# A change to a kernel

A Trainium2 kernel in raw Bass. Each change is traced through the code before it is run; then its result is given, and at the end why.

## The inputs

From the reference program:

~~~python
kernel_name = 'mk_sandwich_d1_jaxref_r4_b2c2d7'
_drawn_inputs = setup_inputs
def setup_inputs(seed: int=0):
    np.random.seed(seed)
    _w = jnp.asarray
    def _L0_attn_setup():
        import jax, jax.numpy as jnp
        import numpy as np
        import math
        B, T, D = (4, 1024, 512)
        H = 16
        HD = D // H
        L = 64
        K_TOP = 4
        key = jax.random.key(seed)
        ks = jax.random.split(key, 10)
        lim = 1.0 / math.sqrt(D)
        u = lambda k, shape: jax.random.uniform(k, shape, jnp.float32, -lim, lim)
        return {'hidden_states': jax.random.normal(ks[0], (B, T, D), jnp.float32), 'Wq': u(ks[1], (D, D)), 'bq': u(ks[2], (D,)), 'Wk': u(ks[3], (D, D)), 'bk': u(ks[4], (D,)), 'Wv': u(ks[5], (D, D)), 'bv': u(ks[6], (D,)), 'Wo': u(ks[7], (D, D)), 'bo': u(ks[8], (D,)), 'latent_keys': jax.random.normal(ks[9], (L, D), jnp.float32) * 0.1}
    _L0_attn_in = _L0_attn_setup()
    def _L0_ffn_setup():
        import jax, jax.numpy as jnp
        import numpy as np
        D_MODEL = 512
        D_EXPERT = 2048
        EPS = 1e-08
        def ternary_quant(w):
            scale = jnp.mean(jnp.abs(w)) + EPS
            q = jnp.clip(jnp.round(w / scale), -1.0, 1.0) * scale
            return w + jax.lax.stop_gradient(q - w)
        key = jax.random.key(seed)
        k_x, k_up, k_gate, k_down = jax.random.split(key, 4)
        std_in = 1.0 / np.sqrt(D_MODEL)
        std_exp = 1.0 / np.sqrt(D_EXPERT)
        return {'x': jax.random.normal(k_x, (4, 512, D_MODEL), dtype=jnp.float32), 'W_up': jax.random.normal(k_up, (D_EXPERT, D_MODEL), dtype=jnp.float32) * std_in, 'W_gate': jax.random.normal(k_gate, (D_EXPERT, D_MODEL), dtype=jnp.float32) * std_in, 'W_down': jax.random.normal(k_down, (D_MODEL, D_EXPERT), dtype=jnp.float32) * std_exp}
    _L0_ffn_in = _L0_ffn_setup()
    _d = {'L0_attn_hidden_states': _L0_attn_in['hidden_states'], 'L0_attn_Wq': _L0_attn_in['Wq'], 'L0_attn_bq': _L0_attn_in['bq'], 'L0_attn_Wk': _L0_attn_in['Wk'], 'L0_attn_bk': _L0_attn_in['bk'], 'L0_attn_Wv': _L0_attn_in['Wv'], 'L0_attn_bv': _L0_attn_in['bv'], 'L0_attn_Wo': _L0_attn_in['Wo'], 'L0_attn_bo': _L0_attn_in['bo'], 'L0_attn_latent_keys': _L0_attn_in['latent_keys'], 'L0_ffn_W_up': _L0_ffn_in['W_up'], 'L0_ffn_W_gate': _L0_ffn_in['W_gate'], 'L0_ffn_W_down': _L0_ffn_in['W_down']}
    _x0 = _d['L0_attn_hidden_states']
    _d['L0_attn_hidden_states'] = jax.random.normal(jax.random.fold_in(jax.random.key(seed), 1), (2, 2048, 512), dtype=_x0.dtype)
    del _x0
    return _d
def setup_inputs(seed=0):
    import zlib
    import numpy as np
    out = dict(_drawn_inputs(seed))
    spreads = {}
    factors = {'L0_attn_bq': 3.303}
    for name, (base, spread) in spreads.items():
        noise = np.random.default_rng([zlib.crc32(name.encode()), seed]).standard_normal(out[name].shape)
        drawn = base * np.exp(spread * noise) if base else spread * noise
        out[name] = jnp.asarray(drawn.astype(out[name].dtype))
    for name, factor in factors.items():
        out[name] = (out[name] * factor).astype(out[name].dtype)
    return out
~~~

## The kernel

This version passes the check below. Parts that the changes do not touch are left out, as marked.

~~~python
from contextlib import ExitStack
import concourse.bass as bass
from concourse import mybir
ALU = mybir.AluOpType
ACT = mybir.ActivationFunctionType
AX = mybir.AxisListType
F32 = mybir.dt.float32
F16 = mybir.dt.float16
U32 = mybir.dt.uint32
RMAX = bass.bass_isa.ReduceOp.max
RADD = bass.bass_isa.ReduceOp.add
P = 128
D = 512
KD = D // P
H = 16
# ... lines 16 to 20 left out
TT = 4
CH = TT * P
PADS = 8 - TOPK
LW = NL + PADS
# ... lines 25 to 35 left out
NPIECE = 8
# ... lines 37 to 53 left out
    before = [] if kind == "first" else [("WO", -1, t) for t in range(TT)]
# ... lines 55 to 57 left out
def build(nc, x, Wq, Wv, Wo, small, bo, Wu, Wg, Wd, out):
    NCH = x.shape[0] * x.shape[1] // CH
    with ExitStack() as ctx:
        def sb(name, shape, dt=F32):
            return ctx.enter_context(nc.sbuf_tensor(name, shape, dt))
        def sem(name):
            return ctx.enter_context(nc.semaphore(name))
# ... lines 65 to 74 left out
        x_in = sb("x_in", [P, TT, D])
# ... lines 76 to 81 left out
        Lr = sb("Lr", [P, H, LW])
        PT = sb("PT", [P, 2, 8, CH], F16)
# ... lines 84 to 139 left out
        ring = ctx.enter_context(nc.psum_tensor("ring", [P, 4, CH], F32))
# ... lines 141 to 144 left out
        x_in_loaded = csem("x_in_loaded", 16)
# ... lines 146 to 148 left out
        xn1_ready = sem("xn1_ready")
        x_hi, x_lo, x_t = sem("x_hi"), sem("x_lo"), [sem(f"x_t{s}") for s in range(2)]
        x0_t = [sem(f"x0_t{t}") for t in range(TT)]
# ... lines 152 to 154 left out
        l_done, l_ready = sem("l_done"), sem("l_ready")
# ... lines 156 to 160 left out
        vw_done, a32_ready, a_hi, a_lo = sem("vw_done"), sem("a32_ready"), sem("a_hi"), sem("a_lo")
# ... lines 162 to 178 left out
        w_loaded = [sem(f"w_loaded{n}") for n in range(24)]
# ... lines 180 to 183 left out
        asum_done, tot_ready, tota_ready, tern_step = (sem(n) for n in ("asum_done", "tot_ready", "tota_ready", "tern_step"))
        tern_scale, own_asum = sem("tern_scale"), sem("own_asum")
        rounded, tern_ready = sem("rounded"), sem("tern_ready")
# ... lines 187 to 189 left out
        FREED = {"Q": (q32_ready, KD), "L": (l_ready, 8),
                 "VW": (a32_ready, KD), "WO": (y_ready, TT)}
        def wait(eng, s, c, per, n):
            v = c * per + max(n, 0)
            if not isinstance(v, int) or v > 0:
                eng.wait_ge(s, v)
        hT32 = hT[:, :, :, :].rearrange("p s e t -> p (s e t)").bitcast(F32)
        pt32 = PT[:, :, :, :].rearrange("p s j t -> p (s j t)").bitcast(F32)
# ... lines 198 to 203 left out
        latL_in = small_in[:, 0:LATL]
        latV_in = small_in[:, LATL:LATL + LATV]
        bqc = small_in[:, LATL + LATV:LATL + LATV + KD]
# ... lines 207 to 221 stand in the diff
            w, q = n // NPIECE, n % NPIECE
            if w < 2:
                return (tu, tg)[w][:, :, 256 * q:256 * q + 256]
# ... lines 225 to 231 stand in the diff
        def residual(is_last):
            return x_in if is_last else x1
        def split_buffers(kind, c, t):
            if kind == "first" and c == 0:
                return (qaT[t // 2][:, :, :].rearrange("p k t -> p (k t)").bitcast(F32)[:, (t % 2) * D:(t % 2 + 1) * D],
                        PT[:, 0, 2 * t:2 * t + 2, :].rearrange("p k t -> p (k t)"))
            if kind == "first":
                return Lb[:, t % 2, 0:D // NL, 0:NL], out_buf[t % 2].bitcast(F16)
            return xn[:, :], halves[:, t % 2, :]
        def prob_halves(kind, t):
            if kind == "first" and t == 1:
                return row[:, :, :].rearrange("p a d -> p (a d)").bitcast(F16).rearrange("p (s d) -> p s d", s=2)
# ... lines 244 to 252 left out
        def chunk(v, c):
            return v[c] if isinstance(c, int) else v[bass.ds(c, 1)].rearrange("a p t d -> (a p) t d")
        plans = {kind: ring_plan(kind) for kind in ("first", "second", "mid", "last", "tail")}
        def bodies(eng, body):
            body(0, "first", True, False, True)
            body(1, "second", True, True, True)
# ... lines 259 to 263 left out
        POOL_LO = ("first", "second")
        block = ctx.enter_context(nc.Block())
        @block.sync
        def _(sp):
            def load_ffn(w, W, *pieces):
                for q in pieces:
                    sp.dma_start(stages[w][q], W[q]).then_inc(w_loaded[NPIECE * w + q], 16)
            def transpose_rows(dst, t, src, done):
                sp.dma_start_transpose(dst[:, :, :, t * P:(t + 1) * P].rearrange("p s k t -> p (s k) t"),
                                       src).then_inc(done, 16)
            for t in range(TT):
                sp.dma_start(x_in[:, t, :], xv[0, :, t, :]).then_inc(x0_loaded[t], 16)
# ... lines 276 to 279 left out
            for t in range(TT):
                sp.wait_ge(x_lo, t + 1)
                transpose_rows(XT, t, split_buffers("first", 0, t)[1], x0_t[t])
# ... lines 283 to 289 stand in the diff
                def s1(t):
                    wait(sp, x_lo, i + 1, TT, t + 1)
                    sp.sem_inc(own_wait_sp, 1)
# ... lines 293 to 295 left out
                def t2(c, t):
# ... lines 297 to 300 left out
                    if kind == "first" and t == 0:
                        sp.wait_ge(tern_ready, after_tern(0, 8))
                    transpose_rows(X1T, t, halves[:, t % 2, :], x1_t[t % 2])
                def pt(t):
                    wait(sp, p_lo, i, TT, t + 1)
                    sp.sem_inc(own_wait_sp, 1)
                    wait(sp, vw_done, i, KD, 0)
                    sp.sem_inc(own_wait_sp, 1)
                    sp.dma_start_transpose(PT[:, :, :, t * P:(t + 1) * P].rearrange("p s k t -> p (s k) t"),
                                           prob_halves(kind, t).rearrange("p s d -> p (s d)")).then_inc(p_t, 16)
                def out(t):
                    wait(sp, out_ready, i - 1, TT, t + 1)
                    sp.dma_start(chunk(ov, i - 1)[:, t, :], out_buf[t % 2]).then_inc(out_stored[t], 16)
                def reload(t):
                    if t == TT - 1:
                        wait(sp, kept, i - 1, 1, 1)
                    else:
# ... lines 318 to 339 stand in the diff
                    s1(1)
                    t2(0, 0)
# ... lines 342 to 349 stand in the diff
                if att:
# ... lines 351 to 362 stand in the diff
                        out(t)
                        if nxt:
                            reload(t)
                if nxt:
                    for t in range(TT):
                        s1(t)
                if ffn and nxt:
# ... lines 370 to 374 left out
                if ffn and not nxt:
# ... lines 376 to 382 left out
        def _(pe):
            def body(i, kind, att, ffn, nxt):
# ... lines 385 to 403 left out
                def q(m):
# ... lines 405 to 408 left out
                    project(0, ring[:, bank, :], m, True).then_inc(q_done, 1)
                def q_half(m, h):
                    if m == 0:
                        for t in (2 * h, 2 * h + 1):
                            pe.wait_ge(x0_t[t], 16)
                    if h == 1:
                        pe.wait_ge(qa32_ready, m + 1)
                    project(0, ring[:, m, :], m, True, half_cols(h)).then_inc((qa_done, q_done)[h], 1)
                def logits(*tiles):
                    if kind != "first":
                        banks = {(t, b): ring[:, bank_of("L", 0, 2 * t + b), :] for t in tiles for b in range(2)}
                    elif 0 in tiles:
                        banks = {(t, b): ug[:, 2 * t + b, :] for t in tiles for b in range(2)}
                    else:
                        wait(pe, q32_ready, i, KD, KD)
                        banks = {(t, b): ring[:, 2 * t + b - 4, :] for t in tiles for b in range(2)}
                    banks = {k: v.rearrange("p (a s q l) -> p a s q l", a=2, s=2, q=2) for k, v in banks.items()}
                    if kind == "first" and 0 in tiles:
                        pe.wait_ge(latL_split[1], 1)
                    for g in range(KD):
                        if kind == "first":
                            wait(pe, qa_lo if 0 in tiles else q_lo, i, KD, g + 1)
                        elif 0 in tiles:
                            wait(pe, q_lo, i, KD, g + 1)
                        for t in tiles:
                            for n, (a, c) in enumerate(((0, 0), (0, 1), (1, 0))):
                                for b in range(2):
                                    rows = slice(64 * b, 64 * b + 64)
                                    last = pe.matmul(banks[t, b][:, g // 2, :, g % 2, :], qaT[a][rows, g, t * P:(t + 1) * P],
                                                     latL[c][rows, g, :].rearrange("p (s l) -> p s l", s=2),
                                                     start=(n == 0), stop=(n == 2))
                                    if g == KD - 1 and n == 2:
                                        last.then_inc(l_done, 1)
                def v(m):
                    if kind == "first":
                        wait(pe, l_ready, i, 8, m + 1)
# ... lines 445 to 447 left out
                    else:
                        bank = ring[:, bank_of("VW", 0, m), :]
# ... lines 450 to 452 left out
                def weigh_half(h):
# ... lines 454 to 456 left out
                    for a in range(2):
                        for n, (b, c) in enumerate(((0, 0), (0, 1), (1, 0))):
                            for r in range(4):
                                for s in range(2):
                                    rows = slice(64 * s, 64 * s + 64)
                                    last = pe.matmul(ug[32 * r:32 * r + 32, 2 * a + s, half_cols(h)], latV[b][rows, 4 * a + r, :],
                                                     PT[rows, c, 4 * a + r, half_cols(h)], start=False, stop=(n == 2), skip_group_check=True)
                                    if n == 2 and r == 3:
                                        last.then_inc((va_done, vw_done)[h], 1)
                def weigh(a):
# ... lines 467 to 470 left out
                    for n, (b, c) in enumerate(((0, 0), (0, 1), (1, 0))):
                        for r in range(4):
                            for s in range(2):
# ... lines 474 to 476 left out
                                if n == 2 and r == 3:
                                    last.then_inc(vw_done, 1)
                def wo(t):
                    bank = bank_of("WO", 0, t)
                    if kind == "first":
                        wait(pe, l_ready, i, 8, 6 if t < 2 else 8)
# ... lines 483 to 495 left out
                def upgate(e, half=None):
                    if kind == "second" and e == 0 and not half:
                        wait(pe, a32_ready, j, KD, KD)
                    if kind == "second" and e % 2 == 0 and not half:
                        pe.wait_ge(tern_ready, after_tern(e // 2, NPIECE + e // 2))
# ... lines 501 to 515 left out
                def down(t):
                    wait(pe, h32_ready, j, NE, NE - 1 if t < 2 else NE)
                    if kind == "second" and t == 0:
                        pe.wait_ge(tern_ready, len(TERN_ORDER))
# ... lines 520 to 526 left out
                if kind == "first":
# ... lines 528 to 530 left out
                    logits(0, 1)
                    for m in range(1, KD):
                        q_half(m, 1)
                    logits(2, 3)
# ... lines 535 to 538 left out
                        wo(2 * h)
                        wo(2 * h + 1)
                    return
# ... lines 542 to 548 stand in the diff
                for e in range(2, NE):
                    if att and e == 2:
                        logits(0, 1)
                    upgate(e)
                    if att and e in logits_after:
                        logits(2 + logits_after.index(e))
                if att:
# ... lines 556 to 558 left out
                    if nxt:
# ... lines 560 to 564 left out
                    down(2 if nxt else 1)
# ... lines 566 to 575 left out
        def _(act):
            def body(i, kind, att, ffn, nxt):
                plan = plans[kind]
                j = i - 1
                def s1_rows(c, t):
# ... lines 581 to 592 left out
                    act.activation(rows, wide(x_in[:, t, :], rows), ACT.Identity, scale=rs1[:, t:t + 1],
                                   bias=nb1[:, t:t + 1]).then_inc(xn1_ready, 1)
                    wait(act, xn1_ready, i + c, TT, t + 1)
# ... lines 596 to 603 left out
                    act.activation(wide(half[:, 0:D], rows), rows, ACT.Copy).then_inc(x_hi, 1)
                def t2_rows(c, t):
# ... lines 606 to 608 left out
                    elif kind == "first":
                        act.wait_ge(asum_done, ASUM_ACT.index(2 * NPIECE - 1) + 1)
                    elif nxt:
# ... lines 612 to 621 left out
                    elif nxt:
# ... lines 623 to 625 left out
                    act.activation(halves[:, t % 2, 0:D], xn[:, :], ACT.Copy).then_inc(x1_hi, 1)
                def weights_hi(w):
                    act.wait_ge(scales, 1 if w == 0 else 2)
                    for k in range(KD):
                        act.activation(wT[w][0][:, k, :], (raw_q, raw_v, raw_o)[w][:, k * D:(k + 1) * D], ACT.Copy,
                                       scale=up[:, WSCALE[w]:WSCALE[w] + 1]).then_inc(wt_hi[w], 1)
                def latL_hi():
                    act.activation(latL[0][:, :, :].rearrange("p g c -> p (g c)"), latL_in, ACT.Copy, scale=up[:, 1:2]).then_inc(latL_split[0], 1)
                def latV_hi():
                    act.activation(latV[0][:, :, :].rearrange("p j d -> p (j d)"), latV_in, ACT.Copy, scale=up[:, 2:3]).then_inc(latV_split[0], 1)
                def abs_sum(n):
                    act.wait_ge(w_loaded[n], 16)
# ... lines 638 to 644 stand in the diff
                    act.activation(matrix(n), source(n), ACT.Sign, bias=nmagic[:, 0:1]).then_inc(tern_ready, 1)
                def q_half(m, h):
                    done, f32, hi, lo = (qa_done, qa32_ready, qa_hi, qa_lo) if h == 0 else (q_done, q32_ready, q_hi, q_lo)
# ... lines 648 to 651 left out
                    act.activation(p32[:, m % 2, cols], ring[:, m, cols], ACT.Identity,
# ... lines 653 to 655 left out
                def vw_half(m, h):
                    done, f32, hi, lo = (va_done, va32_ready, va_hi, va_lo) if h == 0 else (vw_done, a32_ready, a_hi, a_lo)
# ... lines 658 to 667 left out
                def q(m):
# ... lines 669 to 673 left out
                    act.activation(p32[:, m % 2, :], ring[:, plan[("Q", 0, m)][0], :], ACT.Identity,
# ... lines 675 to 678 left out
                def logits(*tiles):
                    for t in tiles:
                        for b in range(2):
                            wait(act, l_done, i, 8, 2 * t + b + 1)
                            if b == 0:
                                wait(act, p_ready, i, TT, t - 1)
                            if kind == "first":
                                bank = ug[:, 2 * t + b, :] if t < 2 else ring[:, 2 * t + b - 4, :]
                            else:
                                bank = ring[:, plan[("L", 0, 2 * t + b)][0], :]
                            act.activation(Lb[:, t % 2, :, :].rearrange("p (a b c) l -> p a b c l", a=2, b=2)[:, :, b, :, 0:NL],
                                           bank.rearrange("p (a c l) -> p a c l", a=2, c=4),
                                           ACT.Copy, scale=clo[:, 0:1]).then_inc(l_ready, 1)
                def exp4(t):
                    wait(act, d4_ready, i, TT, t + 1)
                    act.activation(d4[:, t % 2, :, :], d4[:, t % 2, :, :], ACT.Exp).then_inc(e4_ready, 1)
                def exps(t):
                    wait(act, shifted, i, TT, t + 1)
                    act.activation(Lb[:, t % 2, :, 0:NL], Lb[:, t % 2, :, 0:NL], ACT.Exp).then_inc(e_ready, 1)
                def probs_hi(t):
                    wait(act, p_ready, i, TT, t + 1)
                    if kind == "first" and t == 1:
                        act.wait_ge(latV_split[1], 1)
                        wait(act, scales, 0, 1, 2)
                    elif t:
                        wait(act, p_t, i, 16 * TT, 16 * t)
                    for s in range(2):
                        if t == 0 and ffn:
                            wait(act, x1_t[s], i - 1, 32, 32)
                    act.activation(prob_halves(kind, t)[:, 0, :], Pb, ACT.Copy, scale=1.0 if kind in POOL_LO else PS).then_inc(p_hi, 1)
                def vw(m):
                    wait(act, vw_done, i, KD, m + 1)
# ... lines 711 to 737 left out
                if kind == "first":
# ... lines 739 to 745 left out
                    logits(0)
# ... lines 747 to 749 left out
                    logits(1)
                    weights_hi(1)
                    exp4(0)
                    latV_hi()
                    abs_sum(2)
                    exps(0)
                    weights_hi(2)
                    abs_sum(3)
                    probs_hi(0)
# ... lines 759 to 769 stand in the diff
                    abs_sum(9)
                    exps(2)
                    for m in range(KD):
                        vw_half(m, 0)
                    probs_hi(2)
                    exp4(3)
                    abs_sum(10)
                    abs_sum(11)
                    exps(3)
                    abs_sum(12)
                    abs_sum(13)
                    probs_hi(3)
                    s1_rows(1, 0)
                    s1_rows(1, 1)
                    abs_sum(14)
                    abs_sum(15)
                    sign(0)
# ... lines 787 to 789 left out
                    sign(8)
# ... lines 791 to 793 left out
                    sign(1)
                    sign(9)
                    sign(4)
                    sign(12)
# ... lines 798 to 801 left out
                        t2_rows(-1, 2 + m)
                if kind == "second":
                    sign(2)
# ... lines 805 to 816 stand in the diff
                        if e:
                            hidden_hi(e - 1)
                    if not att:
                        continue
                    if e == 1:
                        logits(0, 1)
                    if e == 1 and nxt:
                        keep_residual()
                    for n in SIGN_AT.get(e, ()) if late else ():
                        sign(n)
                    for q in SUM_AT.get(e, ()) if late else ():
                        abs_sum(2 * NPIECE + q)
                    if e in exp4_at:
                        exp4(exp4_at.index(e))
                    if e in exps_at:
                        exps(exps_at.index(e))
                    if e in probs_at:
                        probs_hi(probs_at.index(e))
                    if e in logits_at:
                        logits(2 + logits_at.index(e))
# ... lines 837 to 847 stand in the diff
                    probs_hi(3)
                if ffn:
                    f_rows(0)
                if nxt:
# ... lines 852 to 857 left out
                if nxt:
# ... lines 859 to 869 left out
                if not nxt:
                    f_rows(2)
                if ffn and not nxt:
# ... lines 873 to 875 left out
        def _(pool):
# ... lines 877 to 882 left out
            def rstd(dst, src, width, var_ready, c, per, n, done):
                wait(pool, var_ready, c, per, n)
                pool.tensor_tensor(dst, src, nh[:, 0:width], ALU.pow).then_inc(done, 1)
# ... lines 886 to 893 left out
            def x0_lo(t):
                pool.wait_ge(x_hi, t + 1)
                rows, half = split_buffers("first", 0, t)
                pool.tensor_tensor(half[:, D:2 * D], rows, half[:, 0:D], ALU.subtract).then_inc(x_lo, 1)
            def body(i, kind, att, ffn, nxt):
# ... lines 899 to 914 left out
                def probs_lo(t):
                    wait(pool, p_hi, i, TT, t + 1)
                    half = prob_halves(kind, t)
                    pool.tensor_tensor(half[:, 1, :], Pb, half[:, 0, :], ALU.subtract).then_inc(p_lo, 1)
# ... lines 919 to 921 left out
                def shift(t):
                    wait(pool, replaced, i, TT, t + 1)
                    buf = Lb[:, t % 2, :, 0:NL]
                    pool.tensor_tensor(buf, buf, v8[:, t % 2, :, 0:1].broadcast_to([P, H, NL]), ALU.subtract).then_inc(shifted, 1)
                def normalise(t):
                    wait(pool, recip_ready, i, TT, t + 1)
                    wait(pool, p_raw, i, TT, t + 1)
                    wait(pool, p_lo, i, TT, t)
                    pool.tensor_tensor(Pb.rearrange("p (h l) -> p h l", h=H), Lb[:, t % 2, :, 0:NL],
                                       r4[:, t % 2, :].rearrange("p (h a) -> p h a", a=1).broadcast_to([P, H, NL]),
                                       ALU.mult).then_inc(p_ready, 1)
# ... lines 933 to 947 left out
                def s1_lo(c, t):
                    wait(pool, x_hi, i + c, TT, t + 1)
                    rows, half = split_buffers(kind, c, t)
                    pool.tensor_tensor(wide(half[:, D:2 * D], rows), rows, wide(half[:, 0:D], rows), ALU.subtract).then_inc(x_lo, 1)
                def rstd_f(t):
                    rstd(rsf[:, t % 2:t % 2 + 1], vaf[:, t % 2:t % 2 + 1], 1, f_var, j, TT, t + 1, f_rstd)
                if kind == "first":
# ... lines 955 to 965 left out
                    shift(0)
                    normalise(0)
                    shift(1)
                    probs_lo(0)
                    normalise(1)
                    probs_lo(1)
                    shift(2)
                    all_sum(0)
                    normalise(2)
                    for m in range(KD):
                        low_a_half(m, 0)
                    shift(3)
                    probs_lo(2)
                    ln1_rstd_of(1)
                    normalise(3)
                    rstd_y(0)
                    probs_lo(3)
# ... lines 983 to 995 left out
                    rstd_x(0, 3)
                    return
# ... lines 998 to 1005 stand in the diff
                    if not att:
                        continue
                    if e in shift_at:
                        shift(shift_at.index(e))
# ... lines 1010 to 1022 stand in the diff
                if nxt:
                    ln1_rstd_of(i + 1)
                if att:
                    normalise(3)
                if late:
                    probs_lo(3)
# ... lines 1029 to 1031 left out
                if nxt:
# ... lines 1033 to 1039 left out
                if nxt:
# ... lines 1041 to 1048 left out
                if nxt:
# ... lines 1050 to 1058 left out
                if not nxt:
# ... lines 1060 to 1063 left out
                if ffn and nxt:
# ... lines 1065 to 1069 left out
        def _(dve):
            def maxima(src, loaded, col):
                dve.wait_ge(loaded, 16)
                dve.tensor_reduce(mx[:, col:col + 1], src, AX.X, ALU.max, apply_absolute_value=True).then_inc(mx_ready, 1)
# ... lines 1074 to 1090 left out
            def abs_sum(n):
                dve.wait_ge(w_loaded[n], 16)
                dve.tensor_reduce(asum[:, n:n + 1], stages[n // NPIECE][n % NPIECE], AX.X, ALU.add, apply_absolute_value=True).then_inc(own_asum, 1)
            def tern_total(w):
                pieces = range(NPIECE * w, NPIECE * w + NPIECE)
                dve.wait_ge(asum_done, max(ASUM_ACT.index(n) + 1 for n in pieces if n in ASUM_ACT))
                if w == 0:
                    dve.wait_ge(own_asum, len(ASUM_DVE))
                dve.reduce_sum(tot[:, w:w + 1], asum[:, NPIECE * w:NPIECE * w + NPIECE], AX.X).then_inc(tot_ready, 1)
            def tern_scale_of(w):
                dve.wait_ge(tota_ready, w + 1)
                dve.tensor_scalar(sw[:, w:w + 1], tota[:, w:w + 1], 1.0 / (E * D), QEPS, ALU.mult, ALU.add).then_inc(tern_step, 1)
                dve.wait_ge(tern_step, w + 1)
                if w == 0:
                    dve.tensor_scalar(cu[:, :], sw[:, 0:1], 0.5 / XS, None, ALU.mult)
# ... lines 1106 to 1112 stand in the diff
                dve.tensor_scalar(src, src, iw[:, w:w + 1], MAGIC, ALU.mult, ALU.add).then_inc(rounded, 1)
            def ffn_scales():
                dve.tensor_tensor(cf[:, 0:1], sw[:, 0:1], sw[:, 1:2], ALU.mult).then_inc(tern_step, 1)
# ... lines 1116 to 1121 left out
            def body(i, kind, att, ffn, nxt):
                plan = plans[kind]
                j = i - 1
                def ln1_stat(c):
                    if kind != "first" or c:
                        wait(dve, x_in_loaded, i + c - 1, 16, 16)
                    for t in range(TT):
                        if kind == "first" and c == 0:
                            dve.wait_ge(x0_loaded[t], 16)
                        last = dve.bn_stats(st1[:, t, :], x_in[:, t, :])
# ... lines 1132 to 1143 left out
                def s1_lo(c, t):
                    wait(dve, x_hi, i + c, TT, t + 1)
                    rows, half = split_buffers(kind, c, t)
                    dve.tensor_tensor(half[:, D:2 * D], rows, half[:, 0:D], ALU.subtract).then_inc(x_lo, 1)
# ... lines 1148 to 1165 left out
                def t2_lo(c, t):
                    wait(dve, x1_hi, i + c, TT, t + 1)
                    dve.tensor_tensor(halves[:, t % 2, D:2 * D], xn[:, :], halves[:, t % 2, 0:D], ALU.subtract).then_inc(x1_lo, 1)
# ... lines 1169 to 1176 left out
                def maxes(t, b):
                    wait(dve, l_ready, i, 8, 2 * t + b + 1)
                    if b == 0:
                        wait(dve, shifted, i, TT, t - 1)
                    dve.sem_inc(own_wait, 1)
                    for h in (8 * a + 4 * b + c for a in range(2) for c in range(4)):
                        last = dve.max(v8[:, t % 2, h, :], Lb[:, t % 2, h, 0:NL])
                    if b:
                        last.then_inc(top8, 1)
                def slots(t):
                    wait(dve, top8, i, TT, t + 1)
                    dve.memset(v8[:, t % 2, :, TOPK:8], PAD).then_inc(v8_ready, 1)
                    wait(dve, recip_ready, i, TT, t - 1)
                    dve.tensor_tensor(d4[:, t % 2, :, :], v8[:, t % 2, :, 0:TOPK],
                                      v8[:, t % 2, :, 0:1].broadcast_to([P, H, TOPK]), ALU.subtract).then_inc(d4_ready, 1)
                def replace(t, b):
                    wait(dve, v8_ready, i, TT, t + 1)
                    wait(dve, p_raw, i, TT, t)
                    if ffn and t == 0 and b == 0:
                        for o in (2, 3):
                            wait(dve, out_stored[o], j, 16, 0)
                    dve.sem_inc(own_wait, 1)
                    for h in range(8 * b, 8 * b + 8):
                        last = dve.match_replace(Lr[:, h, :], v8[:, t % 2, h, :], Lb[:, t % 2, h, :], HIT)
                    if b:
                        last.then_inc(replaced, 1)
                def sums(t):
                    wait(dve, e4_ready, i, TT, t + 1)
                    dve.tensor_reduce(s4[:, t % 2, :], d4[:, t % 2, :, :], AX.X, ALU.add).then_inc(sum_ready, 1)
                    wait(dve, sum_ready, i, TT, t + 1)
                    wait(dve, p_ready, i, TT, t - 1)
                    total = s4[:, t % 2, :]
                    if kind in POOL_LO:
                        total = s4p[:, t % 2, :]
                        dve.tensor_scalar(total, s4[:, t % 2, :], 1.0 / PS, None, ALU.mult).then_inc(sum_scaled, 1)
                        wait(dve, sum_scaled, i, TT, t + 1)
                    dve.reciprocal(r4[:, t % 2, :], total).then_inc(recip_ready, 1)
                def select(t):
# ... lines 1215 to 1218 left out
                def probs_lo(t):
                    wait(dve, p_hi, i, TT, t + 1)
                    dve.scalar_tensor_tensor(out=halves[:, 1, :], in0=Pb, scalar=PS, in1=halves[:, 0, :],
                                             op0=ALU.mult, op1=ALU.subtract).then_inc(p_lo, 1)
# ... lines 1223 to 1231 left out
                def f_b(t):
# ... lines 1233 to 1237 left out
                    if nxt and t == TT - 1:
                        shift = nby_kept[:, :]
                    else:
                        shift = (nby_last if kind == "tail" else nby)[:, t:t + 1]
                    dve.scalar_tensor_tensor(out=nbf[:, s:s + 1], in0=mvf[:, s, 0:1], scalar=rcf[:, s:s + 1],
                                             in1=shift, op0=ALU.mult, op1=ALU.subtract, reverse1=True).then_inc(f_bias, 1)
# ... lines 1244 to 1250 left out
                def y_a(t):
# ... lines 1252 to 1256 left out
                    dve.scalar_tensor_tensor(out=row[:, s, :], in0=ring[:, plan[("WO", 0, t)][0], :], scalar=clo[:, 1:2],
# ... lines 1258 to 1265 left out
                def y_b(t):
                    s = t % 2
                    wait(dve, y_rstd, i, TT, t + 1)
                    if kind == "last":
                        wait(dve, xn1_ready, i, TT, TT)
# ... lines 1271 to 1282 left out
                def y_c(c, t):
                    s = t % 2
                    wait(dve, ln2_rstd, i + c, TT, t + 1)
                    wait(dve, xn2_ready, i + c, TT, t - 1)
                    dve.tensor_scalar(nbx[:, s:s + 1], mvx[:, s, 0:1], rsx[:, s:s + 1], -1.0, ALU.mult, ALU.mult).then_inc(ln2_bias, 1)
                if kind == "first":
                    ln1_stat(0)
                    maxima(raw_q[:, 0:1024], wq_loaded[0], 0)
                    ln1_biases(0)
                    maxima(raw_q[:, 1024:2048], wq_loaded[1], 1)
                    maxima(bqc, small_loaded, 2)
                    maxima(latL_in, small_loaded, 3)
                    dve.wait_ge(mx_ready, 4)
# ... lines 1296 to 1306 left out
                    abs_sum(0)
                    abs_sum(1)
                    maxes(0, 0)
                    maxes(0, 1)
                    slots(0)
                    replace(0, 0)
                    replace(0, 1)
                    powers(1)
                    maxes(1, 0)
                    maxes(1, 1)
                    sums(0)
                    weights_lo(1)
                    select(0)
                    slots(1)
                    replace(1, 0)
                    replace(1, 1)
                    latV_lo()
                    maxes(2, 0)
                    maxes(2, 1)
                    sums(1)
                    select(1)
                    slots(2)
# ... lines 1329 to 1337 left out
                    replace(3, 0)
                    replace(3, 1)
                    ln1_stat(1)
                    tern_scale_of(0)
                    round_to(0)
                    sums(3)
                    select(3)
# ... lines 1345 to 1349 left out
                    tern_total(1)
                    y_c(0, 0)
                    y_c(0, 1)
                    tern_scale_of(1)
                    round_to(8)
                    t2_lo(0, 0)
                    t2_lo(0, 1)
                    round_to(1)
                    round_to(9)
                    round_to(4)
                    round_to(12)
# ... lines 1361 to 1364 left out
                    round_to(2)
                    y_c(0, 2)
                    y_c(0, 3)
                    round_to(10)
                    round_to(5)
                    round_to(13)
                    t2_lo(0, 2)
                    t2_lo(0, 3)
# ... lines 1373 to 1384 stand in the diff
                         4: [(maxes, 1, 0), (maxes, 1, 1)], 5: [(slots, 1), (select, 0)],
                         6: [(replace, 1, 0)], 7: [(replace, 1, 1), (sums, 1)],
                         8: [(probs_lo, 0), (maxes, 2, 0)], 9: [(maxes, 2, 1), (select, 1)],
                         10: [(slots, 2), (replace, 2, 0)], 11: [(replace, 2, 1), (sums, 2)],
                         12: [(probs_lo, 1), (maxes, 3, 0)], 13: [(maxes, 3, 1), (select, 2)],
                         14: [(slots, 3), (replace, 3, 0)], 15: [(replace, 3, 1), (sums, 3)]}
                for e in range(NE):
                    if ffn:
                        hidden(e)
                    if nxt and e == 0:
                        keep_bias()
                    if att:
# ... lines 1397 to 1407 stand in the diff
                    replace(3, 0)
                    replace(3, 1)
                    sums(3)
                elif att:
                    probs_lo(2)
                if nxt:
                    ln1_stat(1)
                if att:
                    select(3)
                if nxt:
# ... lines 1418 to 1421 left out
                if att and not late:
                    probs_lo(3)
                if nxt:
# ... lines 1425 to 1432 left out
                if nxt:
# ... lines 1434 to 1502 left out
~~~

## The check

Each version is built for the chip and then run in the instruction-level simulator with its race detector on. The run must end, and the outputs must be finite and agree with the reference within bounds. A version can fail by a data race, a semaphore race, a deadlock, NaN or inf, wrong values, a read of memory that it has not written, or a refusal by the build. The simulator fills memory that was never written with NaN and refuses most reads of bytes that still belong to an earlier tile.

## Change 1, to the kernel above

~~~diff
--- before.py
+++ after.py
@@ -207,15 +207,17 @@
         bvc = small_in[:, LATL + LATV + KD:SMALL]
         def piece(flat, q):
             return flat[:, 1024 * q:1024 * q + 1024]
+        xin32 = x_in[:, :, :].rearrange("p t d -> p (t d)")
         stage_u, stage_g = ([piece(x1t32, s), piece(ugt32, s), piece(td32, 2 * s), piece(td32, 2 * s + 1)] +
                             [piece(hT32, 4 * s + n) for n in range(4)] for s in range(2))
-        stage_d = [piece(pt32, q % 4) for q in range(NPIECE)]
+        stage_d = [piece(pt32, q) for q in range(4)] + [piece(xin32, q) for q in range(2)] + [piece(pt32, q) for q in (2, 3)]
+        again_d = [piece(pt32, q) for q in range(2)] + [piece(xin32, q) for q in range(2)] + stage_d[4:]
         stages = [stage_u, stage_g, stage_d]
         junk = xn[:, :].bitcast(F16)
         late_junk = Lr[:, :, :].rearrange("p h l -> p (h l)")[:, 0:D].bitcast(F16)
         ASUM_DVE = (0, 1)
-        ASUM_ACT = tuple(n for n in range(24) if n not in ASUM_DVE)
-        TERN_ORDER = (0, 8, 1, 9, 4, 12, 2, 10, 5, 13, 3, 11, 6, 14, 7, 15, 20, 21, 22, 23, 16, 17, 18, 19)
+        ASUM_ACT = (2, 3, 4, 16, 17, 5, 18, 19, 6, 7) + tuple(range(8, 16)) + tuple(range(20, 24))
+        TERN_ORDER = (0, 8, 1, 9, 4, 12, 2, 10, 5, 13, 3, 11, 6, 14, 22, 23, 16, 17, 7, 15, 20, 21, 18, 19)
         def after_tern(*pieces):
             return max(TERN_ORDER.index(n) for n in pieces) + 1
         def matrix(n):
@@ -225,7 +227,7 @@
             return td[:, 2 * q:2 * q + 2, :]
         def source(n):
             w, q = n // NPIECE, n % NPIECE
-            return stages[w][q].rearrange("p (k e) -> p k e", k=KD) if w < 2 else stages[w][q].rearrange("p (j d) -> p j d", j=2)
+            return stages[w][q].rearrange("p (k e) -> p k e", k=KD) if w < 2 else again_d[q].rearrange("p (j d) -> p j d", j=2)
         xv = x.rearrange("b (c p t) d -> (b c) p t d", p=P, t=TT)
         ov = out.rearrange("b (c p t) d -> (b c) p t d", p=P, t=TT)
         out_buf = [Lr[:, :, :].rearrange("p h l -> p (h l)")[:, D * s:D * s + D] for s in range(2)]
@@ -283,7 +285,13 @@
                 if t == 1:
                     sp.dma_start(raw_o, Wo).then_inc(wo_loaded, 16)
                     load_ffn(0, Wu, 0, 1)
-            load_ffn(0, Wu, 2, 3, 4, 5, 6, 7)
+            load_ffn(0, Wu, 2, 3, 4)
+            for t in range(TT):
+                sp.wait_ge(x0_t[t], 16)
+            load_ffn(2, Wd, 0, 1)
+            load_ffn(0, Wu, 5)
+            load_ffn(2, Wd, 2, 3)
+            load_ffn(0, Wu, 6, 7)
             load_ffn(1, Wg, *range(NPIECE))
             sp.dma_start(bo_b[:, :], bo.rearrange("(a d) -> a d", a=1).broadcast_to([P, D])).then_inc(bo_loaded, 16)
             def body(i, kind, att, ffn, nxt):
@@ -318,22 +326,16 @@
                         wait(sp, out_ready, i - 1, TT, t + 1)
                     sp.sem_inc(own_wait_sp, 1)
                     sp.dma_start(x1[:, t, :], chunk(xv, i)[:, t, :]).then_inc(x_res_loaded[t], 16)
-                def down_sums(q):
-                    if q < 4:
-                        wait(sp, vw_done, i, KD, KD)
-                    else:
-                        sp.wait_ge(asum_done, ASUM_ACT.index(2 * NPIECE + q - 4) + 1)
-                    sp.dma_start(stage_d[q], Wd[q]).then_inc(w_loaded[2 * NPIECE + q], 16)
-                def down_again(q):
-                    sp.wait_ge(tern_ready, after_tern(2 * NPIECE + q + 4))
-                    sp.dma_start(stage_d[q], Wd[q]).then_inc(w_loaded[2 * NPIECE + q], 16)
-                if nxt:
+                def down_piece(q, again=False):
+                    sp.dma_start((again_d if again else stage_d)[q], Wd[q]).then_inc(w_loaded[2 * NPIECE + q], 16)
+                if nxt and kind != "second":
                     wait(sp, xn1_ready, i, TT, TT)
                     sp.dma_start(x_in[:, :, :], chunk(xv, i + 1)).then_inc(x_in_loaded, 16)
                 if kind == "first":
                     sp.wait_ge(wt_lo[0], KD)
                     for t in range(TT):
                         sp.dma_start(x1[:, t, :], xv[0, :, t, :]).then_inc(x_res_loaded[t], 16)
+                    sp.wait_ge(asum_done, ASUM_ACT.index(19) + 1)
                     for t in range(TT):
                         pt(t)
                     s1(0)
@@ -342,8 +344,14 @@
                     s1(2)
                     t2(0, 1)
                     s1(3)
-                    for q in range(4):
-                        down_sums(q)
+                    wait(sp, vw_done, i, KD, KD)
+                    down_piece(6)
+                    down_piece(7)
+                    wait(sp, xn1_ready, i + 1, TT, TT)
+                    down_piece(4)
+                    down_piece(5)
+                    down_piece(0, True)
+                    down_piece(1, True)
                     t2(0, 2)
                     t2(0, 3)
                     return
@@ -351,12 +359,17 @@
                     if nxt:
                         reload(3)
                     if kind == "second":
-                        for q in range(4, NPIECE):
-                            down_sums(q)
-                        for q in range(4):
-                            down_again(q)
-                        sp.wait_ge(tern_ready, len(TERN_ORDER))
-                    for t in range(TT):
+                        sp.wait_ge(tern_ready, after_tern(16, 17, 22, 23))
+                        pt(0)
+                        sp.wait_ge(tern_ready, after_tern(20, 21))
+                        down_piece(2, True)
+                        down_piece(3, True)
+                        pt(1)
+                        sp.wait_ge(tern_ready, after_tern(18, 19))
+                        sp.dma_start(x_in[:, :, :], chunk(xv, i + 1)).then_inc(x_in_loaded, 16)
+                        pt(2)
+                        pt(3)
+                    for t in range(TT if kind != "second" else 0):
                         pt(t)
                 if ffn:
                     for t in range(2):
@@ -542,7 +555,7 @@
                 if att:
                     for m in range(KD):
                         q(m)
-                logits_after = (12, 15) if kind == "second" else (6, 10)
+                logits_after = (8, 12) if kind == "second" else (6, 10)
                 for half in range(2):
                     upgate(0, half)
                     upgate(1, half)
@@ -638,7 +651,7 @@
                     before = ASUM_ACT.index(n)
                     if before:
                         act.wait_ge(asum_done, before)
-                    act.activation(late_junk if n >= 2 * NPIECE else junk, stages[n // NPIECE][n % NPIECE], ACT.Abs,
+                    act.activation(late_junk if n >= 20 else junk, stages[n // NPIECE][n % NPIECE], ACT.Abs,
                                    accum_out=asum[:, n:n + 1]).then_inc(asum_done, 1)
                 def sign(n):
                     act.wait_ge(rounded, after_tern(n))
@@ -759,11 +772,15 @@
                     exp4(1)
                     logits(2)
                     abs_sum(4)
+                    abs_sum(16)
+                    abs_sum(17)
+                    exps(1)
                     abs_sum(5)
-                    exps(1)
+                    abs_sum(18)
+                    abs_sum(19)
+                    probs_hi(1)
                     abs_sum(6)
                     abs_sum(7)
-                    probs_hi(1)
                     exp4(2)
                     logits(3)
                     abs_sum(8)
@@ -805,12 +822,12 @@
                     sign(10)
                     sign(5)
                 late = kind == "second"
-                SIGN_AT = {0: (13,), 2: (3, 11), 3: (6, 14), 4: (7, 15), 7: (20, 21), 8: (22, 23), 10: (16, 17), 11: (18, 19)}
-                SUM_AT = {3: (0, 1), 4: (2, 3), 5: (4, 5), 6: (6, 7)}
-                exp4_at = (8, 12) if late else (3, 6, 11, 15)
-                exps_at = (11, 15) if late else (5, 9, 13)
-                probs_at = (13,) if late else (7, 11, 15)
-                logits_at = (13,) if late else (7, 11)
+                SIGN_AT = {0: (13, 3), 2: (11,), 4: (6,), 5: (14,), 7: (22, 23), 8: (16,), 9: (17, 7), 10: (15,), 11: (20, 21), 12: (18,), 14: (19,)}
+                SUM_AT = {2: (4,), 3: (5, 6), 4: (7,)}
+                exp4_at = (5, 9, 13) if late else (3, 6, 11, 15)
+                exps_at = (6, 10, 14) if late else (5, 9, 13)
+                probs_at = (8, 12, 15) if late else (7, 11, 15)
+                logits_at = (9, 13) if late else (7, 11)
                 for e in range(NE):
                     if ffn:
                         tanh(e)
@@ -837,11 +854,6 @@
                 if ffn:
                     hidden_hi(NE - 1)
                 if late:
-                    probs_hi(1)
-                    logits(3)
-                    exp4(2)
-                    exps(2)
-                    probs_hi(2)
                     exp4(3)
                 if att:
                     exps(3)
@@ -998,8 +1010,8 @@
                 for m in range(KD if att else 0):
                     low_q(m)
                 late = kind == "second"
-                shift_at = (8, 12) if late else (2, 6, 10, 14)
-                normalise_at = (10,) if late else (4, 8, 12)
+                shift_at = (4, 9, 14) if late else (2, 6, 10, 14)
+                normalise_at = (7, 12) if late else (4, 8, 12)
                 for e in range(NE):
                     if ffn:
                         hidden_lo(e)
@@ -1010,13 +1022,10 @@
                     if e in normalise_at:
                         normalise(normalise_at.index(e))
                         if late:
-                            probs_lo(0)
+                            probs_lo(normalise_at.index(e))
                     if late and e == 5:
                         all_sum(2)
                 if late:
-                    normalise(1)
-                    probs_lo(1)
-                    shift(2)
                     normalise(2)
                     probs_lo(2)
                     shift(3)
@@ -1106,7 +1115,7 @@
                 dve.reciprocal(iw[:, w:w + 1], sw[:, w:w + 1]).then_inc(tern_scale, 1)
                 dve.wait_ge(tern_scale, w + 1)
             def round_to(n):
-                w, src = n // NPIECE, stages[n // NPIECE][n % NPIECE]
+                w, src = n // NPIECE, (again_d if n >= 2 * NPIECE else stages[n // NPIECE])[n % NPIECE]
                 if w == 2:
                     q = n % NPIECE
                     dve.wait_ge(w_loaded[n], 32 if q < 4 else 16)
@@ -1373,12 +1382,13 @@
                     return
                 late = kind == "second"
                 if late:
-                    AFTER = {0: [(round_to, 3), (round_to, 11)], 1: [(round_to, 6), (round_to, 14)], 2: [(round_to, 7), (round_to, 15)],
-                             3: [(maxes, 0, 0)], 4: [(maxes, 0, 1), (slots, 0)], 5: [(tern_total, 2), (tern_scale_of, 2), (ffn_scales,)],
-                             6: [(round_to, 20), (round_to, 21)], 7: [(round_to, 22), (round_to, 23), (replace, 0, 0)],
-                             8: [(replace, 0, 1), (sums, 0)], 9: [(round_to, 16), (maxes, 1, 0)], 10: [(round_to, 17), (round_to, 18), (maxes, 1, 1)],
-                             11: [(round_to, 19), (slots, 1), (select, 0)], 12: [(replace, 1, 0)], 13: [(replace, 1, 1), (sums, 1)],
-                             14: [(maxes, 2, 0)], 15: [(maxes, 2, 1), (select, 1)]}
+                    AFTER = {0: [(round_to, 3), (round_to, 11)], 1: [(round_to, 6), (round_to, 14)], 2: [(maxes, 0, 0), (maxes, 0, 1)],
+                             3: [(slots, 0), (replace, 0, 0)], 4: [(replace, 0, 1), (sums, 0)], 5: [(tern_total, 2), (maxes, 1, 0)],
+                             6: [(tern_scale_of, 2), (ffn_scales,), (round_to, 22), (round_to, 23)], 7: [(maxes, 1, 1), (slots, 1), (select, 0)],
+                             8: [(round_to, 16), (round_to, 17), (replace, 1, 0)], 9: [(replace, 1, 1), (sums, 1)],
+                             10: [(round_to, 7), (round_to, 15), (round_to, 20)], 11: [(round_to, 21), (maxes, 2, 0)],
+                             12: [(maxes, 2, 1), (slots, 2), (select, 1)], 13: [(replace, 2, 0), (round_to, 18)],
+                             14: [(replace, 2, 1), (sums, 2)], 15: [(round_to, 19), (maxes, 3, 0)]}
                 else:
                     AFTER = {0: [], 1: [(maxes, 0, 0), (maxes, 0, 1)],
                          2: [(slots, 0), (replace, 0, 0)], 3: [(replace, 0, 1), (sums, 0)],
@@ -1397,11 +1407,6 @@
                         for f, *a in AFTER[e]:
                             f(*a)
                 if late:
-                    slots(2)
-                    replace(2, 0)
-                    replace(2, 1)
-                    sums(2)
-                    maxes(3, 0)
                     maxes(3, 1)
                     select(2)
                     slots(3)
~~~

### Trace

1. Hunks, in order.
- Stages: `xin32` views x_in (2048 fp32, two 1024 pieces). `stage_d` becomes PT 0–3, x_in 0–1, PT 2–3. `again_d` is PT 0–1, x_in 0–1, x_in 0–1, PT 2–3. `ASUM_ACT` and `TERN_ORDER` are reordered, and `source` uses `again_d` for w = 2.
- SP prologue: W_down pieces 0–3 load after all `x0_t`, between W_up pieces.
- SP body: `down_piece` replaces `down_sums` and `down_again`. The "second" load of x_in moves. In "first" an `asum_done` wait precedes `pt`, and six pieces load after the `vw_done` and `xn1_ready` waits. In "second" `pt` is interleaved with reloads.
- PE: `logits_after` becomes (8, 12).
- ACT: `late_junk` only for n >= 20; sums 16–19 join "first"; `SIGN_AT`, `SUM_AT`, `exp4_at`, `exps_at`, `probs_at`, `logits_at` move, and the tail shrinks.
- Pool: `shift_at` (4, 9, 14), `normalise_at` (7, 12), with the tail cut.
- DVE: `round_to` uses `again_d`; the `AFTER` table is redrawn and the tail cut.

2. Do the piece sizes fit? PT is 2·8·512 = 8192 fp16, or 4096 fp32, exactly four pieces. x_in is 4·512 = 2048 fp32, exactly two. Every slice stays in bounds.

3. Can the early loads into PT overwrite the first chunk's split halves? `split_buffers("first", 0, t)` puts the halves in PT, read by `transpose_rows(XT, t, ...)`, which increments `x0_t[t]` by 16. The prologue waits `sp.wait_ge(x0_t[t], 16)` for all four t before `load_ffn(2, Wd, 0, 1)`. The full count of 16 means the transfer has finished, as the Trainium skill's DMA page states. Closed.

4. Does `pt` in "first" overwrite pieces still being summed? `sp.wait_ge(asum_done, ASUM_ACT.index(19) + 1)` is 8. The printed ACT order is 2, 3, 4, 16, 17, 5, 18, 19, so count 8 means 16–19 are summed. Then `down_piece(6)` waits `vw_done` = 4. `weigh_half(1)` gives 2 per `a`, 4 in all, so PT's readers are finished. Closed.

5. Does loading pieces 4 and 5 into x_in destroy chunk 1? The wait is `wait(sp, xn1_ready, i + 1, TT, TT)`, value 8, after the ACT Identity reads of chunk 1 that increment `xn1_ready`. The old "second" load used the same value. The new x_in load for chunk 2 follows `tern_ready` for 18 and 19, the last pieces there; DVE's `ln1_stat(1)` waits `x_in_loaded` 32 for it. Closed on the printed lines.

6. Do the orders agree with the counts? DVE rounding: 0, 8, 1, 9, 4, 12, 2, 10, 5, 13, then 3, 11, 6, 14, 22, 23, 16, 17, 7, 15, 20, 21, 18, 19. That equals `TERN_ORDER`. ACT signs: 0, 8, 1, 9, 4, 12, 2, 10, 5, then 13, 3, 11, 6, 14, 22, 23, 16, 17, 7, 15, 20, 21, 18, 19. Same sequence, so the counted waits name the right pieces. Sums 20–23 also follow `ASUM_ACT`.

7. Order is right, but is each sign reachable at its slot? `sign(n)` begins `act.wait_ge(rounded, after_tern(n))`, and `rounded` is raised only by DVE's `round_to`. Slots, ACT against DVE:
- 3: sign at 0, round at 0. 11: 2 against 0. 6: 4 against 1. 14: 5 against 1.
- 22 and 23: 7 against 6. 16: 8 against 8. 17: 9 against 8.
- 7: sign at 9, round at 10. 15: 10 against 10.
- 20: 11 against 10. 21: 11 against 11.
- 18: sign at 12, round at 13. 19: sign at 14, round at 15.
Three signs stand in an earlier slot than their rounding. In the previous tables none did: for example 17 was 10 against 10 and 19 was 11 against 11.

8. Is a later DVE slot reachable while ACT waits in slot 9? In ACT slot 9 the printed order is tanh(9), `hidden_hi(8)`, then the `SIGN_AT` loop (`sign(17)`, `sign(7)`), then sums, then `if e in exp4_at: exp4(exp4_at.index(e))`. With `exp4_at = (5, 9, 13)`, slot 9 issues `exp4(1)` after `sign(7)`. `TERN_ORDER.index(7)` is 18, so `sign(7)` waits for `rounded` 19.

9. What does DVE do before its 19th rounding? The 18th is `round_to(17)` in slot 8. Slot 8 ends with `(replace, 1, 0)`, slot 9 is `[(replace, 1, 1), (sums, 1)]`, and slot 10 begins with `round_to(7)`. `sums(1)` opens with `wait(dve, e4_ready, i, TT, t + 1)`: i = 1, TT = 4, t = 1, value 6. Chunk 0 gave four; `exp4(0)` in slot 5 gives the fifth; the sixth is `exp4(1)`. Its only increment is `act.activation(d4..., ACT.Exp).then_inc(e4_ready, 1)`.

10. So ACT holds at `sign(7)` with `rounded` at 18, needing 19. DVE holds in `sums(1)` with `e4_ready` at 5, needing 6, ahead of `round_to(7)`. `exp4(1)` stands behind `sign(7)` on ACT. Could either engine overtake? The Trainium skill states that the ScalarE and VectorE queues are strict FIFO, so neither gets past its wait. No other printed line raises `rounded` or `e4_ready`. The cycle holds on every schedule, with no left-out line in it.

11. The left-out `hidden(e)` presumably needs tanh(e) as well, which would give a second cycle through slot 10, but the finding does not rest on it. Signs 18 and 19 lie beyond the stop.

12. Does anything fail before that? Slots 5 and 6 are worth a check. `tern_total(2)` in DVE slot 5 needs sum 23, in ACT slot 4; Pool's `all_sum(2)` at e = 5 follows `shift(0)` at e = 4, whose `replaced` comes from DVE slot 4. `tern_scale_of(2)` in slot 6 is then served. `exps(0)` in ACT slot 6 needs that shift, also served. `sign(22)` in slot 7 has its rounding in slot 6. The engines reach slot 9 of the second body.

13. Weighing: buffers and counts close where printed, while the two-engine cycle over `rounded` and `e4_ready` is certain and no earlier race was found. The forecast is that the run stops in the second body with ACT at `sign(7)` and DVE at `sums(1)`.

Verdict before the run: it deadlocks (chance of passing: 3 in 100).

### Result

The version failed with a data race.

~~~text
RaceCondition: Single-core race (core 0)
WRITE(Lr) without proper synchronization with prior op WRITE(Lr) which is Activation instruction #143, but this WRITE is only synchronized with Activation instructions through #140.
Prior Instruction I-4140 : ACT Activation wait:S[asum_done]>=20 out=[dt.float16@Lr_set:[[2176, 128], [1, 1024]], dt.float32@asum_set+22:[[24, 128], [1, 1]]] in=[dt.float32@PT_set+2048:[[4096, 128], [1, 1024]], 0, 1, 0] func=ActivationFunctionType.Abs  update:S[asum_done]++1
Current Instruction I-6100 : DVE MatchReplace out=[dt.float32@Lr_set:[[1088, 128], [1, 68]]] in=[dt.float32@v8_set:[[256, 128], [1, 8]], dt.float32@Lb_set:[[2176, 128], [1, 68]]] imm_value=-1e+30 
~~~

## Trying a fix

ACT's instruction #143 is `abs_sum(22)`: its output `late_junk` lies in `Lr`. DVE's `replace(0, 0)` writes `Lr` covered only through #140. The change set `SUM_AT` to slots 2, 3 and 4, but moved that replace to slot 3, ahead of `tern_total(2)`, whose wait used to cover the sums. DVE must wait for all 22 `asum_done` first; waiting in `replace` keeps both tables.

Steps 7 to 10 found the next stop. Signs 7, 18 and 19 need slots 10, 13 and 15. Pool's `hidden_lo(e)` likely needs ACT's `hidden_hi(e)`, issued in slot e + 1. Then `probs_hi(1)` in 12 precedes `normalise(1)`, `exps(2)` in 14 precedes `shift(2)`, and `probs_hi(2)` in 15 precedes the tail's `normalise(2)`. Each must stand one place later.

~~~diff
--- before.py
+++ after.py
@@ -823,9 +823,9 @@
                     sign(5)
                 late = kind == "second"
-                SIGN_AT = {0: (13, 3), 2: (11,), 4: (6,), 5: (14,), 7: (22, 23), 8: (16,), 9: (17, 7), 10: (15,), 11: (20, 21), 12: (18,), 14: (19,)}
+                SIGN_AT = {0: (13, 3), 2: (11,), 4: (6,), 5: (14,), 7: (22, 23), 8: (16,), 9: (17,), 10: (7, 15), 11: (20, 21), 13: (18,), 15: (19,)}
                 SUM_AT = {2: (4,), 3: (5, 6), 4: (7,)}
                 exp4_at = (5, 9, 13) if late else (3, 6, 11, 15)
-                exps_at = (6, 10, 14) if late else (5, 9, 13)
-                probs_at = (8, 12, 15) if late else (7, 11, 15)
+                exps_at = (6, 10, 15) if late else (5, 9, 13)
+                probs_at = (8, 13) if late else (7, 11, 15)
                 logits_at = (9, 13) if late else (7, 11)
                 for e in range(NE):
@@ -855,4 +855,5 @@
                     hidden_hi(NE - 1)
                 if late:
+                    probs_hi(2)
                     exp4(3)
                 if att:
@@ -1202,4 +1203,6 @@
                     wait(dve, v8_ready, i, TT, t + 1)
                     wait(dve, p_raw, i, TT, t)
+                    if kind == "second" and t == 0 and b == 0:
+                        dve.wait_ge(asum_done, len(ASUM_ACT))
                     if ffn and t == 0 and b == 0:
                         for o in (2, 3):
~~~

The wait for 22 orders every `late_junk` write before the first `match_replace`. It is served from ACT slot 4, which needs only `hidden(3)` and the rounding of piece 6, both already issued by DVE. Signs keep `TERN_ORDER`, and no sign now precedes its rounding. Pool's results are asked for only after the likely `hidden_hi` they need. The risk is a wait in left-out lines, or a second race in the reused `PT` and `x_in` that the first stop hid. Chance of passing: 66 in 100.

The patched version passed the check.

The run confirms that the version as a whole passes; it was not run on a chip. The `asum_done` wait cures the race, giving up overlap of `replace(0, 0)` with the last sums. Moving that replace behind `tern_total(2)` was another place. No run tested the sign, `exps` and `probs_hi` moves alone; the latter two rest on a guess about left-out `hidden_lo`. "needs only" is false: each sum also has `act.wait_ge(w_loaded[n], 16)`.

## Why change 1 failed

The deciding rule is in the Trainium skill's overview: engines run independently and are ordered only through semaphores. Before the change DVE passed `tern_total(2)` in slot 5 and reached `replace(0, 0)` in slot 7, which protected `Lr`. On a chip a late sum could overwrite values that `match_replace` had already put there.

The trace in hindsight. No step tested the `Lr` scratch. Step 1 recorded "`late_junk` only for n >= 20" and dropped it. Step 12 asked "Does anything fail before that?" but began at slots 5 and 6 and took the sums only as inputs of `tern_total(2)`, ignoring their main output. Its last sentence, that the engines reach slot 9 of the second body, is false for this run, which stopped at `replace(0, 0)` in DVE slot 3. The printed tables and the `late_junk` line were enough to find the overlap. Step 13's "buffers and counts close where printed" was therefore false, and its forecast named the wrong failure.

The cycle of steps 8 to 10 recounts correctly, but it lies later than the reported race, and no run showed it by itself. The patched version lacks it, since `sign(7)` stands in slot 10 there, after `exp4(1)` in slot 9.

To carry over. When an instruction table is reordered, check for every moved read or write which earlier entry's wait had protected its buffer, and include the discarded main output of accumulate-only instructions as a write.
